# A change to a kernel

A Trainium2 kernel in raw Bass. Each change is traced through the code before it is run; then its result is given, and at the end why.

## The inputs

From the reference program:

~~~python
kernel_name = 'mk_adj_preln_d2_adj_512_f775d3'
~~~

The reference program's inputs, by name, type and shape:

~~~text
x: float32 [4096, 512]
adj: int32 [4096, 4096]
L0_gnn_W: float32 [512, 512]
L0_gnn_a_src: float32 [8, 64]
L0_gnn_a_dst: float32 [8, 64]
L1_gnn_W_self: float32 [512, 512]
L1_gnn_b_self: float32 [512]
L1_gnn_W_nb: float32 [512, 512]
L1_gnn_b_nb: float32 [512]
L1_gnn_W_comb: float32 [1024, 512]
L1_gnn_b_comb: float32 [512]
~~~

## The kernel

This version passes the check below. Parts that the changes do not touch are left out, as marked.

~~~python
import concourse.bass as bass
from concourse import mybir
from contextlib import ExitStack
F32 = mybir.dt.float32
BF16 = mybir.dt.bfloat16
FP16 = mybir.dt.float16
I32 = mybir.dt.int32
ALU = mybir.AluOpType
ACT = mybir.ActivationFunctionType
AX = mybir.AxisListType
RMAX = bass.bass_isa.ReduceOp.max
P = 128
F = 512
FC = F // P
H = 8
D = F // H
DE = D + 1
PP, PM = 3, 2
VP, VALW = PP * DE, (PP + PM) * DE
GSCALE = 2.0 ** 4
MSCALE = 2.0 ** 8
SLOPE = 0.2
EPS = 1e-5
BIG = float(2 ** 60)
IB = 1024
KB = IB // P
IB1 = 512
G = 2
LG = 4
RS, RM = 8, 4
BANKS = 8
def build(nc, x, adj, W, a_src, a_dst, W_self, b_self, W_nb, b_nb, W_comb, b_comb, out):
    N = x.shape[0]
    NT = N // P
    NB = N // IB
    NB1 = N // IB1
    NG = NT // G
    NL = NT // LG
    JQ = N // 4
    TQ = JQ // P
    TI = IB1 // P
    CB = TQ * TI * P // 1024
    def dram(name, shape, dt):
        return nc.dram_tensor(name, shape, dt, kind="Internal").ap()
    maskT = dram("maskT_dram", (N, N), BF16)
    diag_raw = dram("diag_dram", (P, NT, P), BF16)
    s_rows = dram("s_rows_dram", (NB, H, IB), F32)
    vals = dram("vals_dram", (H, P, NT, VALW), BF16)
    attn = dram("attn_dram", (NB, H, P, KB * D), F32)
    x1_self = dram("x1_self_dram", (NT, P, 2, F), F32)
    whole = ExitStack()
    with whole:
        def sem(name):
            return whole.enter_context(nc.semaphore(name))
        def sb(ctx, name, shape, dt):
            return ctx.enter_context(nc.sbuf_tensor(name, shape, dt))
        PS = whole.enter_context(nc.psum_tensor("PS", [P, BANKS, 512], F32))
        def bank16(b, dt):
            return PS[:, b, :].bitcast(dt)
        identf = sb(whole, "identf", [P, P], F32)
        identb = sb(whole, "identb", [P, P], BF16)
        d_s = sb(whole, "d_s", [P, NT, 2 * H], F32)
        deg = sb(whole, "deg", [P, NT], F32)
        rdeg = sb(whole, "rdeg", [P, NT], F32)
        a_i = sb(whole, "a_i", [P, H, NT], F32)
        c_i = sb(whole, "c_i", [P, H, NT], F32)
        bias_j = sb(whole, "bias_j", [P, NB, H, NT], F32)
        region = sb(whole, "region", [P, NT * F], F32)
        XH = region[:].rearrange("p (t f) -> p t f", t=NT)
        mt = region[:].bitcast(BF16).rearrange("p (t i) -> p t i", t=NT)
        x1 = region[:, 0:2 * KB * F].rearrange("p (e k f) -> p e k f", e=2, k=KB)
        at = region[:, 2 * KB * F:].rearrange("p (e h k d) -> p e h k d", e=2, h=H, k=KB)
        m1b = region[:, 2 * KB * F:].bitcast(BF16).rearrange("p (t i) -> p t i", t=NT)
        fused = sb(whole, "fused", [P, 2 * FC + 1, F], F32)
        dg_bf = dg_0 = fused[:, 0:NT * P // (2 * F), :].bitcast(BF16).rearrange("p k (t c) -> p (k t) c", c=P)
        dg_in0 = fused[:, FC:FC + NT * P // (2 * F), :].bitcast(I32).rearrange("p k (t c) -> p (k t) c", c=P)
        with ExitStack() as ctx:
            Wl = sb(ctx, "Wl", [P, FC, F], F32)
            WT = sb(ctx, "WT", [P, FC, F], F32)
            Wa = sb(ctx, "Wa", [P, FC, 2 * H], F32)
            a_blk = sb(ctx, "a_blk", [P, FC, 2 * H], F32)
            rstd = sb(ctx, "rstd", [P, NT], F32)
            nmr = sb(ctx, "nmr", [P, NT], F32)
            stats = sb(ctx, "stats", [P, NT, 6], F32)
            mv = sb(ctx, "mv", [P, NT, 2], F32)
            ve, sd, tmp = (sb(ctx, n, [P, NT], F32) for n in ("ve", "sd", "tmp"))
            adj_in = sb(ctx, "adj_in", [P, 2, TI, JQ], I32)
            mask = sb(ctx, "mask", [P, 2, TI, JQ], BF16)
            stage = sb(ctx, "stage", [P, 2, TQ, IB1], BF16)
            half1, half2, half3 = (sb(ctx, f"half{i}", [P, TI, JQ >> i], BF16) for i in (1, 2, 3))
            h0 = sb(ctx, "h0", [P, 2, F], F32)
            h0T = sb(ctx, "h0T", [P, 2, FC, P], F32)
            degq = sb(ctx, "degq", [P, NT, 4], F32)
            dg_T = sb(ctx, "dg_T", [P, NT, P], BF16)
            dg_in = (dg_in0, stage[:, 0].bitcast(I32).rearrange("p t (a c) -> p (t a) c", c=P))
            XP = 4
            x_in = [sem(f"x_in{i}") for i in range(XP)]
            w_in, a_in, ident_set, a_cleared, w_ps, w_copied, stats_done, var_ready, sd_ready, norm_ready = (
                sem(n) for n in ("w_in", "a_in", "ident_set", "a_cleared", "w_ps", "w_copied", "stats_done", "var_ready",
                                 "sd_ready", "norm_ready"))
            adj_ld = [sem(f"adj_ld{i}") for i in range(2)]
            stage_out = [sem(f"stage_out{i}") for i in range(2)]
            mask_ready, trans_done, stage_ready, h0_ready, h0T_ps, h0T_ready, h_ps, h_copied, ds_copied, halved, deg_done = (
                sem(n) for n in ("mask_ready", "trans_done", "stage_ready", "h0_ready", "h0T_ps", "h0T_ready", "h_ps",
                                 "h_copied", "ds_copied", "halved", "deg_done"))
            dg_ld = [sem(f"dg_ld{i}") for i in range(2)]
            dg_cast, dg_ps, dg_copied, dg_out = (sem(n) for n in ("dg_cast", "dg_ps", "dg_copied", "dg_out"))
            B_H0T, B_H, B_DS = 4, 5, 6
            def row(a, n):
                return a[:, bass.ds(n, 1), :].rearrange("p o f -> p (o f)")
            def diagonal(a, first, tiles):
                return bass.AP(tensor=a.tensor, offset=first * (P * N + P), ap=[[N, P], [P * N + P, tiles], [1, P]])
            with nc.Block() as block:
                @block.sync
                def _(sp):
                    sp.dma_start(Wl[:], W.rearrange("(c p) f -> p c f", p=P)).then_inc(w_in, 16)
                    n = NT // XP
                    for i in range(XP):
                        sp.dma_start(XH[:, i * n:(i + 1) * n, :],
                                     x[i * n * P:(i + 1) * n * P, :].rearrange("(t p) f -> p t f", p=P)).then_inc(x_in[i], 16)
                    for half in range(2):
                        sp.dma_start(dg_in[half], diagonal(adj, half * (NT // 2), NT // 2)).then_inc(dg_ld[half], 16)
                    with sp.Fori(0, NB1) as b:
                        for q in range(4):
                            sp.wait_ge(mask_ready, b * 4 + q + 1)
                            sp.dma_start(adj_in[:, q % 2],
                                         adj[bass.ds(b * IB1, IB1), q * JQ:(q + 1) * JQ].rearrange("(t p) c -> p t c", p=P)
                                         ).then_inc(adj_ld[q % 2], 16)
                @block.gpsimd
                def _(pool):
                    nc.gpsimd.memset(a_blk[:], 0.0).then_inc(a_cleared, 1)
                    nc.gpsimd.memset(identf[:], 0.0).then_inc(ident_set, 1)
                    nc.gpsimd.memset(identb[:], 0.0).then_inc(ident_set, 1)
                    pool.wait_ge(ident_set, 2)
                    for m in (identf, identb):
                        nc.gpsimd.affine_select(out=m[:], in_=m[:], compare_op=ALU.not_equal, fill=1.0, base=0,
                                                pattern=[[-1, P]], channel_multiplier=1).then_inc(ident_set, 1)
                    pool.wait_ge(dg_copied, 2)
                    pool.dma_start(diag_raw, dg_T[:]).then_inc(dg_out, 16)
                    for i in range(2):
                        pool.wait_ge(stage_out[i], 16 * 2 * NB1 + 16)
                    pool.wait_ge(dg_out, 16)
                @block.vector
                def _(dve):
                    dve.sem_inc(mask_ready, 2)
                    dve.sem_inc(h_copied, 1)
                    dve.sem_inc(ds_copied, 1)
                    dve.wait_ge(w_ps, 1)
                    nc.vector.tensor_copy(WT[:], PS[:, 0:FC, :]).then_inc(w_copied, 1)
                    for t in range(NT):
                        if t % (NT // XP) == 0:
                            dve.wait_ge(x_in[t // (NT // XP)], 16)
                        nc.vector.bn_stats(stats[:, t, :], XH[:, t, :]).then_inc(stats_done, 1)
                    for t in range(NT):
                        dve.wait_ge(stats_done, t + 1)
                        nc.vector.bn_aggr(mv[:, t, :], stats[:, t, :]).then_inc(stats_done, 1)
                    dve.wait_ge(stats_done, 2 * NT)
                    nc.vector.tensor_scalar(ve[:], mv[:, :, 1], EPS, None, ALU.add).then_inc(var_ready, 1)
                    step = [0]
                    def link(ins):
                        step[0] += 1
                        ins.then_inc(norm_ready, 1)
                        dve.wait_ge(norm_ready, step[0])
                    dve.wait_ge(sd_ready, 1)
                    link(nc.vector.reciprocal(rstd[:], sd[:]))
                    link(nc.vector.tensor_tensor(tmp[:], rstd[:], rstd[:], ALU.mult))
                    link(nc.vector.tensor_tensor(tmp[:], tmp[:], ve[:], ALU.mult))
                    link(nc.vector.tensor_scalar(tmp[:], tmp[:], -0.5, 1.5, ALU.mult, ALU.add))
                    link(nc.vector.tensor_tensor(rstd[:], rstd[:], tmp[:], ALU.mult))
                    link(nc.vector.scalar_tensor_tensor(out=nmr[:], in0=mv[:, :, 0], scalar=-1.0, in1=rstd[:],
                                                        op0=ALU.mult, op1=ALU.mult))
                    dve.wait_ge(w_ps, 2)
                    nc.vector.tensor_copy(Wa[:], PS[:, FC, 0:FC * 2 * H].rearrange("p (k h) -> p k h", k=FC)).then_inc(w_copied, 1)
                    for half in range(2):
                        dve.wait_ge(dg_ld[half], 16)
                        o = half * (NT // 2)
                        nc.vector.tensor_scalar(dg_bf[:, o:o + NT // 2, :], dg_in[half], 0.0, None, ALU.is_gt).then_inc(dg_cast, 1)
                    dve.wait_ge(dg_ps, 1)
                    v = PS[:, 0:NT // 8, :].bitcast(BF16).rearrange("p b (t c) -> p (b t) c", c=P)
                    nc.vector.tensor_copy(dg_T[:], v).then_inc(dg_copied, 1)
                    dve.wait_ge(dg_copied, 1)
                    nc.vector.tensor_tensor(dg_0[:], dg_T[:], identb[:].unsqueeze(1).to_broadcast([P, NT, P]),
                                            ALU.max).then_inc(dg_copied, 1)
                    def cast(b, q, e):
                        dve.wait_ge(adj_ld[q % 2], (e + q // 2 + 1) * 16)
                        dve.wait_ge(trans_done, (b * 4 + q + 1) * CB)
                        nc.vector.tensor_scalar(mask[:, q % 2], adj_in[:, q % 2], 0.0, None, ALU.is_gt).then_inc(mask_ready, 1)
                    def degrees(b, q):
                        n = b * 4 + q
                        dve.wait_ge(mask_ready, n + 3)
                        src = mask[:, q % 2]
                        for i, dst in enumerate((half1, half2, half3)):
                            w = JQ >> (i + 1)
                            nc.vector.tensor_tensor(dst[:], src[:, :, 0:w], src[:, :, w:2 * w], ALU.add).then_inc(halved, 1)
                            dve.wait_ge(halved, n * 3 + i + 1)
                            src = dst
                        nc.vector.tensor_reduce(degq[:, bass.ds(b * TI, TI), q:q + 1].rearrange("p t o -> p (t o)"),
                                                half3[:], AX.X, ALU.add).then_inc(deg_done, 1)
                    def products_out(b, q):
                        n = b * 4 + q
                        dve.wait_ge(h_ps, n + 1)
                        nc.vector.tensor_scalar(row(XH, n), PS[:, B_H, :], 1.0, None, ALU.mult).then_inc(h_copied, 1)
                        nc.vector.tensor_copy(row(d_s, n), PS[:, B_DS, 0:2 * H]).then_inc(ds_copied, 1)
                    def quarters(b, last):
                        for q in range(4):
                            if q < 3:
                                cast(b, q + 1, b * 2)
                            elif not last:
                                cast(b + 1, 0, b * 2 + 2)
                            degrees(b, q)
                            products_out(b, q)
                    cast(0, 0, 0)
                    with dve.Fori(0, NB1 - 1) as b:
                        quarters(b, False)
                    quarters(NB1 - 1, True)
                    dve.wait_ge(deg_done, 4 * NB1)
                    nc.vector.tensor_reduce(deg[:], degq[:], AX.X, ALU.add).then_inc(deg_done, 1)
                    dve.wait_ge(deg_done, 4 * NB1 + 1)
                    nc.vector.tensor_scalar(deg[:], deg[:], 1.0, GSCALE, ALU.max, ALU.mult).then_inc(deg_done, 1)
                    dve.wait_ge(deg_done, 4 * NB1 + 2)
                    nc.vector.reciprocal(rdeg[:], deg[:]).then_inc(deg_done, 1)
                @block.scalar
                def _(act):
                    act.wait_ge(a_cleared, 1)
                    with nc.allow_non_contiguous_dma(reason="64-element columns of the attention vectors"):
                        for h in range(H):
                            rows = slice((h % 2) * D, (h % 2 + 1) * D)
                            for o, a in ((0, a_dst), (H, a_src)):
                                act.dma_start(a_blk[rows, h // 2, o + h:o + h + 1],
                                              a[h, :].rearrange("(d o) -> d o", o=1)).then_inc(a_in, 16)
                    act.wait_ge(var_ready, 1)
                    nc.scalar.activation(sd[:], ve[:], ACT.Sqrt).then_inc(sd_ready, 1)
                    act.wait_ge(norm_ready, 6)
                    act.sem_inc(stage_ready, CB)
                    act.sem_inc(h0T_ready, 1)
                    for i in range(2):
                        act.sem_inc(stage_out[i], 16)
                    with act.Fori(0, NB1) as b:
                        for q in range(4):
                            n = b * 4 + q
                            act.wait_ge(h0T_ps, n + 1)
                            nc.scalar.activation(h0[:, q % 2], row(XH, n), ACT.Relu,
                                                 bias=nmr[:, bass.ds(n, 1)], scale=rstd[:, bass.ds(n, 1)]).then_inc(h0_ready, 1)
                            act.wait_ge(h0T_ps, n + 3)
                            nc.scalar.activation(h0T[:, q % 2], PS[:, B_H0T, :].rearrange("p (k c) -> p k c", k=FC),
                                                 ACT.Copy).then_inc(h0T_ready, 1)
                            act.wait_ge(stage_out[q % 2], (b * 2 + q // 2 + 1) * 16)
                            for c in range(CB):
                                act.wait_ge(trans_done, (n + 2) * CB + c + 1)
                                nc.scalar.activation(stage[:, q % 2, 2 * c:2 * c + 2, :],
                                                     bank16(c, BF16).rearrange("p (t i) -> p t i", t=2), ACT.Copy).then_inc(stage_ready, 1)
                            act.wait_ge(stage_ready, (n + 2) * CB)
                            act.dma_start(maskT[q * JQ:(q + 1) * JQ, bass.ds(b * IB1, IB1)].rearrange("(t p) c -> p t c", p=P),
                                          stage[:, q % 2]).then_inc(stage_out[q % 2], 16)
                @block.tensor
                def _(pe):
                    pe.wait_ge(ident_set, 4)
                    pe.wait_ge(w_in, 16)
                    for k in range(FC):
                        for c in range(FC):
                            last = nc.tensor.transpose(PS[:, k, c * P:(c + 1) * P], Wl[:, c, k * P:(k + 1) * P], identf[:])
                    last.then_inc(w_ps, 1)
                    pe.wait_ge(a_in, 32 * H)
                    for k in range(FC):
                        for c in range(FC):
                            last = nc.tensor.matmul(PS[:, FC, k * 2 * H:(k + 1) * 2 * H], Wl[:, c, k * P:(k + 1) * P], a_blk[:, c, :],
                                                    start=c == 0, stop=c == FC - 1)
                    last.then_inc(w_ps, 1)
                    pe.sem_inc(trans_done, 2 * CB)
                    pe.sem_inc(h0T_ps, 2)
                    pe.wait_ge(w_copied, 2)
                    pe.wait_ge(dg_cast, 2)
                    for t in range(NT):
                        last = nc.tensor.transpose(bank16(t // 8, BF16)[:, (t % 8) * P:(t % 8 + 1) * P], dg_bf[:, t, :], identb[:])
                    last.then_inc(dg_ps, 1)
                    pe.wait_ge(dg_copied, 1)
                    with pe.Fori(0, NB1) as b:
                        for q in range(4):
                            n = b * 4 + q
                            pe.wait_ge(mask_ready, n + 3)
                            for c in range(CB):
                                pe.wait_ge(stage_ready, n * CB + c + 1)
                                for k in range(2):
                                    for ti in range(TI):
                                        o = (k * TI + ti) * P
                                        last = nc.tensor.transpose(bank16(c, BF16)[:, o:o + P],
                                                                   mask[:, q % 2, ti, (2 * c + k) * P:(2 * c + k + 1) * P], identb[:])
                                last.then_inc(trans_done, 1)
                            pe.wait_ge(h0_ready, n + 1)
                            pe.wait_ge(h0T_ready, n + 1)
                            for k in range(FC):
                                last = nc.tensor.transpose(PS[:, B_H0T, k * P:(k + 1) * P], h0[:, q % 2, k * P:(k + 1) * P], identf[:])
                            last.then_inc(h0T_ps, 1)
                            pe.wait_ge(h_copied, n + 1)
                            pe.wait_ge(ds_copied, n + 1)
                            pe.wait_ge(h0T_ready, n + 2)
                            for k in range(FC):
                                nc.tensor.matmul(PS[:, B_H, :], h0T[:, q % 2, k, :], WT[:, k, :], start=k == 0, stop=k == FC - 1)
                            for k in range(FC):
                                last = nc.tensor.matmul(PS[:, B_DS, 0:2 * H], h0T[:, q % 2, k, :], Wa[:, k, :],
                                                        start=k == 0, stop=k == FC - 1)
                            last.then_inc(h_ps, 1)
        with ExitStack() as ctx:
            bp = sb(ctx, "bp", [P, H, NT], F32)
            bm = sb(ctx, "bm", [P, H, NT], F32)
            dc = sb(ctx, "dc", [P, H, NT], F32)
            t_i = sb(ctx, "t_i", [P, H, NT], F32)
            lk = sb(ctx, "lk", [P, H, NT], F32)
            dmax = sb(ctx, "dmax", [P, H], F32)
            dall = sb(ctx, "dall", [P, H], F32)
            s_T = sb(ctx, "s_T", [NT, H, P], F32)
            val = sb(ctx, "val", [P, 2, 2, NT, DE], F32)
            Wp = sb(ctx, "Wp", [P, FC, F], F32)
            WpT = sb(ctx, "WpT", [P, FC, F], F32)
            Wc = sb(ctx, "Wc", [P, FC, F], F32)
            bcol = sb(ctx, "bcol", [P, 2 * FC], F32)
            bwide = sb(ctx, "bwide", [P, 2 * FC, P], F32)
            bc_row = sb(ctx, "bc_row", [P, F], F32)
            sb(ctx, "clear", [P, 256], F32)
            parts = sb(ctx, "parts", [P, 2, NT, VALW], BF16)
            dmax_ready, dall_ready, small, exp_done, sT_ps, sT_ready, s_out = (
                sem(n) for n in ("dmax_ready", "dall_ready", "small", "exp_done", "sT_ps", "sT_ready", "s_out"))
            val_ready, hi_ready, rest_ready, mid_ready, minus_ready, plus_ready = (
                sem(n) for n in ("val_ready", "hi_ready", "rest_ready", "mid_ready", "minus_ready", "plus_ready"))
            parts_out = [sem(f"parts_out{i}") for i in range(2)]
            b_in, wide, fused_ps, fused_copied = (sem(n) for n in ("b_in", "wide", "fused_ps", "fused_copied"))
            wp_in = [sem(f"wp_in{i}") for i in range(2)]
            wc_in = [sem(f"wc_in{i}") for i in range(2)]
            B_W, B_BIAS = 2, 7
            d_v = d_s[:, :, 0:H].rearrange("p t h -> p h t")
            s_v = d_s[:, :, H:2 * H].rearrange("p t h -> p h t")
            dall_b = dall[:].unsqueeze(2).to_broadcast([P, H, NT])
            def part(e, i):
                p = parts[:, e, :, i * DE:(i + 1) * DE]
                return p if i < PP else p.bitcast(FP16)
            with nc.Block() as block:
                @block.sync
                def _(sp):
                    for e in range(2):
                        sp.sem_inc(parts_out[e], 16)
                    sp.dma_start(Wp[:], W_self.rearrange("(c p) f -> p c f", p=P)).then_inc(wp_in[0], 16)
                    sp.dma_start(Wc[:], W_comb[0:F, :].rearrange("(c p) f -> p c f", p=P)).then_inc(wc_in[0], 16)
                    sp.wait_ge(sT_ready, 1)
                    for b in range(NB):
                        sp.dma_start(s_rows[b].rearrange("h (k p) -> k h p", p=P), s_T[b * KB:(b + 1) * KB]).then_inc(s_out, 16)
                    for h in range(H - 1):
                        if h == 1:
                            sp.wait_ge(fused_ps, 1)
                            sp.dma_start(Wp[:], W_nb.rearrange("(c p) f -> p c f", p=P)).then_inc(wp_in[1], 16)
                        if h == 3:
                            sp.wait_ge(fused_ps, 2)
                            sp.dma_start(Wc[:], W_comb[F:2 * F, :].rearrange("(c p) f -> p c f", p=P)).then_inc(wc_in[1], 16)
                        sp.wait_ge(minus_ready, h + 1)
                        sp.wait_ge(plus_ready, h + 3)
                        sp.dma_start(vals[h], parts[:, h % 2]).then_inc(parts_out[h % 2], 16)
                    sp.wait_ge(parts_out[0], 16 + 16 * (H // 2))
                    sp.wait_ge(parts_out[1], 16 * (H // 2))
                    sp.wait_ge(s_out, 16 * NB)
                    sp.wait_ge(dg_out, 32)
                @block.gpsimd
                def _(pool):
                    pool.sem_inc(plus_ready, 2)
                    pool.dma_start(diagonal(maskT, 0, NT), dg_0).then_inc(dg_out, 16)
                    with nc.allow_non_contiguous_dma(reason="bias columns"):
                        pool.dma_start(bcol[:, 0:FC], b_self.rearrange("(c p) -> p c", p=P)).then_inc(b_in, 16)
                        pool.dma_start(bcol[:, FC:], b_nb.rearrange("(c p) -> p c", p=P)).then_inc(b_in, 16)
                    pool.dma_start(bc_row[:], b_comb.rearrange("(o f) -> o f", o=1).to_broadcast([P, F])).then_inc(b_in, 16)
                    pool.wait_ge(dmax_ready, 1)
                    nc.gpsimd.partition_all_reduce(dall[:], dmax[:], P, RMAX).then_inc(dall_ready, 1)
                    pool.wait_ge(b_in, 48)
                    nc.gpsimd.tensor_copy(bwide[:], bcol[:].unsqueeze(2).to_broadcast([P, 2 * FC, P])).then_inc(wide, 1)
                    with pool.Fori(0, H // 2) as hp:
                        for e in range(2):
                            pool.wait_ge(mid_ready, hp * 2 + e + 1)
                            nc.gpsimd.tensor_tensor(part(e, 2), val[:, e, 0], part(e, 1), ALU.subtract).then_inc(plus_ready, 1)
                @block.tensor
                def _(pe):
                    for h in range(H):
                        last = nc.tensor.transpose(PS[0:NT, h // 4, (h % 4) * P:(h % 4 + 1) * P], d_s[:, :, H + h], identf[:])
                    last.then_inc(sT_ps, 1)
                    for i in range(2):
                        pe.wait_ge(wp_in[i], 16)
                        if i:
                            pe.wait_ge(fused_copied, 2)
                        for k in range(FC):
                            for c in range(FC):
                                last = nc.tensor.transpose(PS[:, B_W + k, c * P:(c + 1) * P], Wp[:, c, k * P:(k + 1) * P], identf[:])
                        last.then_inc(fused_ps, 1)
                        pe.wait_ge(wc_in[i], 16)
                        pe.wait_ge(wide, 1)
                        for c in range(FC):
                            nc.tensor.matmul(PS[:, B_BIAS, :], bwide[:, i * FC + c, :], Wc[:, c, :],
                                             start=i == 0 and c == 0, stop=i == 1 and c == FC - 1)
                        pe.wait_ge(fused_copied, 2 * i + 1)
                        for k in range(FC):
                            for c in range(FC):
                                last = nc.tensor.matmul(PS[:, B_W + k, :], WpT[:, c, k * P:(k + 1) * P], Wc[:, c, :],
                                                        start=c == 0, stop=c == FC - 1)
                        last.then_inc(fused_ps, 1)
                @block.vector
                def _(dve):
                    step = [0]
                    def link(ins):
                        step[0] += 1
                        ins.then_inc(small, 1)
                        dve.wait_ge(small, step[0])
                    nc.vector.tensor_reduce(dmax[:], d_v, AX.X, ALU.max).then_inc(dmax_ready, 1)
                    for b in range(NB):
                        nc.vector.tensor_scalar(bias_j[:, b], d_v, BIG, None, ALU.mult)
                    dve.wait_ge(sT_ps, 1)
                    nc.vector.tensor_scalar(s_T[:], PS[0:NT, 0:2, :].rearrange("t b (h p) -> t (b h) p", p=P), BIG, None,
                                            ALU.mult).then_inc(sT_ready, 1)
                    dve.wait_ge(dall_ready, 1)
                    link(nc.vector.tensor_tensor(dc[:], d_v, dall_b, ALU.subtract))
                    link(nc.vector.tensor_tensor(t_i[:], s_v, dall_b, ALU.add))
                    link(nc.vector.scalar_tensor_tensor(out=lk[:], in0=t_i[:], scalar=SLOPE, in1=t_i[:], op0=ALU.mult, op1=ALU.max))
                    link(nc.vector.tensor_tensor(a_i[:], t_i[:], lk[:], ALU.subtract))
                    link(nc.vector.scalar_tensor_tensor(out=c_i[:], in0=t_i[:], scalar=SLOPE, in1=lk[:], op0=ALU.mult,
                                                        op1=ALU.subtract))
                    dve.wait_ge(exp_done, 4)
                    link(nc.vector.tensor_scalar(bm[:], bm[:], MSCALE, None, ALU.mult))
                    link(nc.vector.tensor_scalar(c_i[:], c_i[:], 1.0 / MSCALE, None, ALU.mult))
                    with dve.Fori(0, H // 2) as hp:
                        def value(e, s):
                            b_ = (bp, bm)[s][:, bass.ds(hp * 2 + e, 1), :].rearrange("p o t -> p (o t)")
                            nc.vector.tensor_tensor(val[:, e, s, :, 0:D], XH[:, :, bass.ds((hp * 2 + e) * D, D)],
                                                    b_.unsqueeze(2).to_broadcast([P, NT, D]), ALU.mult)
                            nc.vector.tensor_copy(val[:, e, s, :, D:DE], b_.unsqueeze(2)).then_inc(val_ready, 1)
                        def rest(e):
                            dve.wait_ge(hi_ready, hp * 4 + e * 2 + 1)
                            nc.vector.tensor_tensor(val[:, e, 0], val[:, e, 0], part(e, 0), ALU.subtract).then_inc(rest_ready, 1)
                        def minus_rest(e):
                            dve.wait_ge(hi_ready, hp * 4 + e * 2 + 2)
                            nc.vector.tensor_tensor(part(e, 4), val[:, e, 1], part(e, 3), ALU.subtract).then_inc(minus_ready, 1)
                        dve.wait_ge(plus_ready, hp * 2 + 1)
                        value(0, 0)
                        value(0, 1)
                        rest(0)
                        dve.wait_ge(plus_ready, hp * 2 + 2)
                        value(1, 0)
                        minus_rest(0)
                        value(1, 1)
                        rest(1)
                        minus_rest(1)
                    dve.wait_ge(fused_copied, 5)
                    nc.vector.tensor_tensor(fused[:, 2 * FC, :], fused[:, 2 * FC, :], bc_row[:], ALU.add).then_inc(wide, 1)
                @block.scalar
                def _(act):
                    def copied(dst, b0, banks, done):
                        act.wait_ge(fused_ps, done)
                        nc.scalar.activation(dst, PS[:, b0:b0 + banks, :], ACT.Copy).then_inc(fused_copied, 1)
                    act.wait_ge(small, 1)
                    nc.scalar.activation(bp[:], dc[:], ACT.Exp).then_inc(exp_done, 1)
                    nc.scalar.activation(bm[:], dc[:], ACT.Exp, scale=SLOPE).then_inc(exp_done, 1)
                    act.wait_ge(small, 5)
                    nc.scalar.activation(a_i[:], a_i[:], ACT.Exp).then_inc(exp_done, 1)
                    nc.scalar.activation(c_i[:], c_i[:], ACT.Exp).then_inc(exp_done, 1)
                    for hp in range(H // 2):
                        def hi(e, s):
                            act.wait_ge(val_ready, hp * 4 + e * 2 + s + 1)
                            nc.scalar.activation(part(e, s * PP), val[:, e, s], ACT.Copy).then_inc(hi_ready, 1)
                        def mid(e):
                            act.wait_ge(rest_ready, hp * 2 + e + 1)
                            nc.scalar.activation(part(e, 1), val[:, e, 0], ACT.Copy).then_inc(mid_ready, 1)
                        act.wait_ge(parts_out[0], (hp + 1) * 16)
                        hi(0, 0)
                        hi(0, 1)
                        mid(0)
                        act.wait_ge(parts_out[1], (hp + 1) * 16)
                        hi(1, 0)
                        hi(1, 1)
                        mid(1)
                        i = hp // 2
                        if hp == 1:
                            act.wait_ge(dg_out, 32)
                        if hp % 2 == 0:
                            copied(WpT[:], B_W, FC, 2 * i + 1)
                        else:
                            copied(fused[:, i * FC:(i + 1) * FC, :], B_W, FC, 2 * i + 2)
                    copied(fused[:, 2 * FC, :].unsqueeze(1), B_BIAS, 1, 4)
        m1_ld = [whole.enter_context(nc.semaphore(f"m1_ld{i}")) for i in range(2)]
        m1_dg = [whole.enter_context(nc.semaphore(f"m1_dg{i}")) for i in range(2)]
        def load_mask(sp, m1_, e, b, count):
            sp.dma_start(m1_[:], maskT[:, bass.ds(b * IB1, IB1)].rearrange("(t p) i -> p t i", p=P)).then_inc(m1_ld[e], 16)
            sp.wait_ge(m1_ld[e], count * 16)
            for ti in range(TI):
                sp.dma_start(m1_[:, bass.ds(b * TI + ti, 1), ti * P:(ti + 1) * P],
                             diag_raw[:, bass.ds(b * TI + ti, 1), :]).then_inc(m1_dg[e], 16)
        x_ld = [sem(f"x_ld{i}") for i in range(2)]
        at_ld = [sem(f"at_ld{i}") for i in range(2)]
        def load_x(sp, b, e):
            sp.dma_start(x1[:, e], x[bass.ds(b * IB, IB), :].rearrange("(k p) f -> p k f", p=P)).then_inc(x_ld[e], 16)
        def load_attention(sp, b, e):
            sp.dma_start(at[:, e].rearrange("p h k d -> p h (k d)"),
                         attn[bass.ds(b, 1)].rearrange("o h p c -> (o p) h c")).then_inc(at_ld[e], 16)
        R = NB * H
        with ExitStack() as ctx:
# ... lines 498 to 507 left out
            o_sb = sb(ctx, "o_sb", [P, KB, D], F32)
            mt_ld = [sem(f"mt_ld{i}") for i in range(2)]
            vt_ld = [sem(f"vt_ld{i}") for i in range(2)]
            srow_ld, srow_used, step_ready, mp_ready, mm_ready, bank_done, acc_ready, acc_free, join, o_out, set_up = (
                sem(n) for n in ("srow_ld", "srow_used", "step_ready", "mp_ready", "mm_ready", "bank_done",
                                 "acc_ready", "acc_free", "join", "o_out", "set_up"))
            ROUND = NG * KB
            JOIN = 7
            bias_f = bias_j[:].rearrange("p b h t -> p (b h t)")
            with nc.Block() as block:
                @block.sync
                def _(sp):
                    def load_srow(b, h):
                        r = b * H + h
                        sp.wait_ge(srow_ld, (r + 1) * 16)
                        sp.wait_ge(srow_used, r + 1)
                        sp.dma_start(srow[:, bass.ds(r % 2, 1)].rearrange("p o i -> p (o i)"),
                                     s_rows[bass.ds(b, 1), bass.ds(h, 1)].rearrange("o q i -> (o q) i").to_broadcast([P, IB])
                                     ).then_inc(srow_ld, 16)
                    def load_groups(b, h, with_mask):
                        r = b * H + h
                        for l in range(NL):
                            js = slice(l * LG, (l + 1) * LG)
                            sp.wait_ge(bank_done, r * ROUND + (l + 1) * (LG // G) * KB)
                            sp.wait_ge(vt_ld[l % 2], (r * (NL // 2) + l // 2 + 1) * 16)
                            sp.dma_start(vt[:, js, :], vals[bass.ds(h, 1), :, js, :].rearrange("o p t c -> (o p) t c")
                                         ).then_inc(vt_ld[l % 2], 16)
                            if with_mask:
                                sp.wait_ge(mt_ld[l % 2], (b * (NL // 2) + l // 2 + 1) * 16)
                                sp.dma_start(mt[:, js, :], maskT[l * LG * P:(l + 1) * LG * P, bass.ds(b * IB, IB)]
                                             .rearrange("(t p) i -> p t i", p=P)).then_inc(mt_ld[l % 2], 16)
                    for ld in (srow_ld, *vt_ld, *mt_ld):
                        sp.sem_inc(ld, 16)
                    with sp.Fori(0, NB) as b:
                        load_srow(b, 0)
                        load_groups(b, 0, True)
                        sp.wait_ge(parts_out[1], 16 + 16 * (H // 2))
                        with sp.Fori(1, H) as h:
                            load_srow(b, h)
                            load_groups(b, h, False)
                    sp.wait_ge(mm_ready, R * NG)
                    load_x(sp, 0, 0)
                    load_attention(sp, 0, 0)
# ... lines 551 to 591 left out
                def _(dve):
                    dve.sem_inc(mp_ready, RS)
                    with dve.Fori(0, NB) as b:
                        with dve.Fori(0, H) as h:
                            with dve.Fori(0, NG // RS) as c:
                                def group(u):
                                    return (b * H + h) * NG + c * RS + u, mt[:, bass.ds(c * (RS * G) + u * G, G), :]
                                def plus(u):
                                    n, m_ = group(u)
                                    l = u * G // LG
                                    dve.wait_ge(step_ready, n + 1)
                                    dve.wait_ge(mt_ld[l % 2], (b * (NL // 2) + c * (RS * G // LG // 2) + l // 2 + 2) * 16)
                                    dve.wait_ge(bank_done, ROUND - (RM - 1) * KB + n * KB)
                                    nc.vector.tensor_tensor(mp[:, u % RM], stp[:, u], m_, ALU.min).then_inc(mp_ready, 1)
                                def minus(u):
                                    n, m_ = group(u)
                                    dve.wait_ge(mp_ready, n + RS + 1)
                                    nc.vector.tensor_tensor(mm[:, u % RM], m_, mp[:, u % RM], ALU.subtract).then_inc(mm_ready, 1)
                                for u in range(0, RS, 2):
                                    plus(u)
                                    plus(u + 1)
                                    minus(u)
                                    minus(u + 1)
                @block.tensor
                def _(pe):
                    pe.sem_inc(bank_done, ROUND)
                    def group(r, c, u, opens):
                        l = u * G // LG
                        pe.wait_ge(vt_ld[l % 2], (r * (NL // 2) + c * (RM * G // LG // 2) + l // 2 + 2) * 16)
                        pe.wait_ge(mm_ready, r * NG + c * RM + u + 1)
                        for k in range(KB):
                            if opens:
                                pe.wait_ge(acc_ready, r * KB + k + 1)
                            for j in range(G):
                                v = vt[:, bass.ds(c * (RM * G) + u * G + j, 1), :].rearrange("p o c -> p (o c)")
                                first = opens and j == 0
                                nc.tensor.matmul(PS[:, k, 0:VP], mp[:, u, j, k * P:(k + 1) * P], v[:, 0:VP],
                                                 start=first, stop=not first, skip_group_check=True)
                                last = nc.tensor.matmul(PS[:, k, VP:VALW], mm[:, u, j, k * P:(k + 1) * P], v[:, VP:VALW].bitcast(FP16),
                                                        start=False, stop=True, skip_group_check=True)
                            last.then_inc(bank_done, 1)
                    with pe.Fori(0, R) as r:
                        for u in range(RM):
                            group(r, 0, u, u == 0)
                        with pe.Fori(1, NG // RM) as c:
                            for u in range(RM):
                                group(r, c, u, False)
                @block.gpsimd
                def _(pool):
                    nc.gpsimd.memset(minus1[:], -1.0).then_inc(set_up, 1)
                    pool.wait_ge(set_up, 1)
                    pool.sem_inc(acc_free, 1)
                    with pool.Fori(0, NB) as b:
                        with pool.Fori(0, H) as h:
                            r = b * H + h
                            def step(n, ins, *also):
                                ins.then_inc(join, 1)
                                pool.wait_ge(join, r * JOIN + n)
                            def rows_of(c):
                                return c[:, bass.ds(h, 1), bass.ds(b * KB, KB)].rearrange("p o k -> p (o k)").unsqueeze(2) \
                                    .to_broadcast([P, KB, DE])
                            pool.wait_ge(acc_ready, (r + 2) * KB)
                            step(1, nc.gpsimd.tensor_tensor(whole_s[:], acc[:, :, 0:PP + 1:PP, :], acc[:, :, 1:PP + 2:PP, :], ALU.add))
                            step(2, nc.gpsimd.tensor_tensor(whole_s[:, :, 0, :], whole_s[:, :, 0, :], acc[:, :, 2, :], ALU.add))
                            pool.sem_inc(acc_free, 1)
                            step(3, nc.gpsimd.tensor_tensor(whole_s[:, :, 0, :], whole_s[:, :, 0, :], rows_of(a_i), ALU.mult))
                            step(4, nc.gpsimd.tensor_tensor(whole_s[:, :, 1, :], whole_s[:, :, 1, :], rows_of(c_i), ALU.mult))
                            step(5, nc.gpsimd.tensor_tensor(joined[:], whole_s[:, :, 0, :], whole_s[:, :, 1, :], ALU.add))
                            step(6, nc.gpsimd.tensor_tensor(rden[:], joined[:, :, D], minus1[:], ALU.pow))
                            pool.wait_ge(o_out, (r + 1) * 16)
                            step(7, nc.gpsimd.tensor_tensor(o_sb[:], joined[:, :, 0:D], rden[:].unsqueeze(2).to_broadcast([P, KB, D]),
                                                            ALU.mult))
        layer1 = ExitStack()
# ... lines 665 to 667 left out
        with ExitStack() as ctx:
# ... lines 669 to 678 left out
            x1_ready, st1, sd1_ready, ln_ready, h1_ready, hT_ps, hT_ready, both_ps, self_ready, gh_ready, gl_ready = (
                sem(n) for n in ("x1_ready", "st1", "sd1_ready", "ln_ready", "h1_ready", "hT_ps", "hT_ready",
                                 "both_ps", "self_ready", "gh_ready", "gl_ready"))
            x1_out = [sem(f"x1_out{i}") for i in range(2)]
            sf_out = [sem(f"sf_out{i}") for i in range(2)]
            LN = 7
            PAIR = 2 * KB
            NPAIR = NB // 2
            with nc.Block() as block:
                @block.sync
                def _(sp):
                    def store(b, bp, e):
                        sp.wait_ge(x1_ready, (b + 1) * KB)
                        sp.dma_start(x1_self[bass.ds(b * KB, KB), :, 0, :].rearrange("k p f -> p k f"), x1[:, e]).then_inc(x1_out[e], 16)
                        for k in range(KB):
                            sp.wait_ge(self_ready, 2 + b * KB + k + 1)
                            sp.dma_start(x1_self[bass.ds(b * KB + k, 1), :, 1, :].rearrange("o p f -> (o p) f"),
                                         sf[:, k % 2]).then_inc(sf_out[k % 2], 16)
                        sp.wait_ge(x1_out[e], (bp + 2) * 16)
                    for e in range(2):
                        sp.sem_inc(x1_out[e], 16)
                        sp.sem_inc(sf_out[e], 16)
                    load_x(sp, 1, 1)
                    load_attention(sp, 1, 1)
                    load_mask(sp, m1a, 0, 0, 1)
                    with sp.Fori(0, NPAIR - 1) as bp:
                        for e in range(2):
                            store(bp * 2 + e, bp, e)
                            load_x(sp, bp * 2 + e + 2, e)
                            load_attention(sp, bp * 2 + e + 2, e)
                    for e in range(2):
                        store(NB - 2 + e, NPAIR - 1, e)
                    for e in range(2):
                        sp.wait_ge(sf_out[e], 16 * NT // 2 + 16)
                @block.vector
                def _(dve):
# ... lines 715 to 723 left out
                    def coefficients(b, e, k0=0, k1=KB):
                        ks = slice(k0, k1)
                        call = b + 1 if (k0, k1) == (0, KB) else k0 // (KB // 2)
                        dve.wait_ge(st1, b * 2 * KB + k0 + k1)
# ... lines 728 to 731 left out
                        def ln(n, ins):
                            ins.then_inc(ln_ready, 1)
                            dve.wait_ge(ln_ready, call * LN + n)
# ... lines 735 to 773 left out
                def _(act):
                    def root(call, ks=slice(0, KB)):
                        act.wait_ge(ln_ready, call * LN + 1)
                        nc.scalar.activation(sd1[:, ks], ve1[:, ks], ACT.Sqrt).then_inc(sd1_ready, 1)
                        act.wait_ge(ln_ready, (call + 1) * LN)
# ... lines 779 to 791 left out
                    def tiles(bp, last):
# ... lines 793 to 804 left out
                        high(t0 + PAIR - 1, PAIR - 1)
                    root(0, slice(0, KB // 2))
                    act.sem_inc(hT_ready, 2)
                    normalise(0, 0)
                    transposed(0, 0)
                    normalise(1, 1)
                    root(1, slice(KB // 2, KB))
                    with act.Fori(0, NPAIR - 1) as bp:
                        tiles(bp, False)
                    tiles(NPAIR - 1, True)
                @block.tensor
                def _(pe):
                    def transposes(t, k):
                        pe.wait_ge(h1_ready, t + 1)
                        pe.wait_ge(hT_ready, t + 1)
                        for c in range(FC):
                            last = nc.tensor.transpose(PS[:, k % 2, c * P:(c + 1) * P], h1[:, k % 2, c * P:(c + 1) * P], identf[:])
                        last.then_inc(hT_ps, 1)
                    def products(t, k):
                        pe.wait_ge(hT_ready, t + 3)
                        pe.wait_ge(self_ready, t + 1)
                        pe.wait_ge(gl_ready, t + 1)
                        for w_, bank in ((wsc, 2), (wnc, 4)):
                            for c in range(FC):
                                last = nc.tensor.matmul(PS[:, bank + k % 2, :], h1T[:, k % 2, c, :], w_[:, c, :], start=c == 0, stop=c == FC - 1)
                        last.then_inc(both_ps, 1)
                    pe.sem_inc(hT_ps, 2)
                    pe.sem_inc(both_ps, 2)
                    transposes(0, 0)
                    with pe.Fori(0, NB - 1) as b:
                        for k in range(KB):
                            transposes(b * KB + k + 1, k + 1)
                            products(b * KB + k, k)
                    for k in range(KB):
                        t = (NB - 1) * KB + k
                        if k < KB - 1:
                            transposes(t + 1, k + 1)
                        products(t, k)
        with ExitStack() as ctx:
            xs = sb(ctx, "xs", [P, 4, 2, F], F32)
            fin = sb(ctx, "fin", [P, 2, F], F32)
            xs_ld = [sem(f"xs_ld{i}") for i in range(TI)]
            fin_out = [sem(f"fin_out{i}") for i in range(2)]
            sum_ps, y_ready, fin_ready = (sem(n) for n in ("sum_ps", "y_ready", "fin_ready"))
            JL = 4
            with nc.Block() as block:
                @block.sync
                def _(sp):
                    load_mask(sp, m1b, 1, 1, 1)
                    with sp.Fori(0, NB1 // 2 - 1) as bp:
                        for e, m1_ in enumerate((m1a, m1b)):
                            sp.wait_ge(sum_ps, (bp * 2 + e + 1) * TI)
                            load_mask(sp, m1_, e, bp * 2 + 2 + e, bp + 2)
                @block.gpsimd
                def _(pool):
                    with pool.Fori(0, NB1) as b:
                        for ti in range(TI):
                            pool.wait_ge(fin_ready, b * TI + ti + 1)
                            pool.dma_start(xs[:, ti].rearrange("p s f -> p (s f)"),
                                           x1_self[bass.ds(b * TI + ti, 1)].rearrange("o p s f -> (o p) (s f)")).then_inc(xs_ld[ti], 16)
                @block.tensor
                def _(pe):
                    with pe.Fori(0, NB1 // 2) as bp:
                        for e, m1_ in enumerate((m1a, m1b)):
                            pe.wait_ge(m1_dg[e], (bp + 1) * 16 * TI)
                            for ti in range(TI):
                                pe.wait_ge(y_ready, (bp * 2 + e) * TI + ti + 1)
                                def tiles(j0, first, last_):
                                    for j in range(JL):
                                        for g_ in (gh, gl):
                                            ins = nc.tensor.matmul(
                                                PS[:, ti, :], m1_[:, bass.ds(j0 + j, 1), ti * P:(ti + 1) * P].rearrange("p o c -> p (o c)"),
                                                g_[:, bass.ds(j0 + j, 1), :].rearrange("p o c -> p (o c)"),
                                                start=first and j == 0 and g_ is gh, stop=last_ and j == JL - 1 and g_ is gl)
                                    return ins
                                tiles(0, True, False)
                                with pe.Fori(JL, NT - JL, JL) as j0:
                                    tiles(j0, False, False)
                                tiles(NT - JL, False, True).then_inc(sum_ps, 1)
                @block.vector
                def _(dve):
                    dve.sem_inc(fin_ready, TI)
                    dve.sem_inc(y_ready, TI)
                    with dve.Fori(0, NB1) as b:
                        for ti in range(TI):
                            t = b * TI + ti
                            dve.wait_ge(xs_ld[ti], (b + 1) * 16)
                            dve.wait_ge(fin_out[ti % 2], (b * (TI // 2) + ti // 2 + 1) * 16)
                            dve.wait_ge(sum_ps, t + 1)
                            nc.vector.scalar_tensor_tensor(out=fin[:, ti % 2], in0=PS[:, ti, :], scalar=rdeg[:, bass.ds(t, 1)],
                                                           in1=xs[:, ti, 1, :], op0=ALU.mult, op1=ALU.add).then_inc(y_ready, 1)
                            dve.wait_ge(y_ready, t + TI + 1)
                            nc.vector.scalar_tensor_tensor(out=fin[:, ti % 2], in0=fin[:, ti % 2], scalar=0.0, in1=xs[:, ti, 0, :],
                                                           op0=ALU.max, op1=ALU.add).then_inc(fin_ready, 1)
                @block.scalar
                def _(act):
                    for e in range(2):
                        act.sem_inc(fin_out[e], 16)
                    with act.Fori(0, NB1) as b:
                        for ti in range(TI):
                            t = b * TI + ti
                            act.wait_ge(fin_ready, t + TI + 1)
                            act.dma_start(out[bass.ds(t * P, P), :], fin[:, ti % 2]).then_inc(fin_out[ti % 2], 16)
                    for e in range(2):
                        act.wait_ge(fin_out[e], NT // 2 * 16 + 16)
        layer1.close()
_INS = ["x", "adj", "L0_gnn_W", "L0_gnn_a_src", "L0_gnn_a_dst", "L1_gnn_W_self", "L1_gnn_b_self",
        "L1_gnn_W_nb", "L1_gnn_b_nb", "L1_gnn_W_comb", "L1_gnn_b_comb"]
def kernel(**inputs):
# ... lines 914 to 919 left out
    for name in _INS:
        a = _np.ascontiguousarray(inputs[name])
        arrays[f"in_{name}_dram"] = a
        args.append(nc.dram_tensor(f"in_{name}_dram", a.shape, _mybir.dt.from_np(a.dtype), kind="ExternalInput").ap())
    out = nc.dram_tensor("out_0_dram", inputs["x"].shape, _mybir.dt.float32, kind="ExternalOutput").ap()
# ... lines 925 to 928 left out
~~~

## The check

Each version is built for the chip and then run in the instruction-level simulator with its race detector on. The run must end, and the outputs must be finite and agree with the reference within bounds. A version can fail by a data race, a semaphore race, a deadlock, NaN or inf, wrong values, a read of memory that it has not written, or a refusal by the build. The simulator fills memory that was never written with NaN and refuses most reads of bytes that still belong to an earlier tile.

## Change 1, to the kernel above

~~~diff
--- before.py
+++ after.py
@@ -78,6 +78,7 @@
             Wl = sb(ctx, "Wl", [P, FC, F], F32)
             WT = sb(ctx, "WT", [P, FC, F], F32)
             Wa = sb(ctx, "Wa", [P, FC, 2 * H], F32)
+            a_col = sb(ctx, "a_col", [P, 2, FC], F32)
             a_blk = sb(ctx, "a_blk", [P, FC, 2 * H], F32)
             rstd = sb(ctx, "rstd", [P, NT], F32)
             nmr = sb(ctx, "nmr", [P, NT], F32)
@@ -95,8 +96,8 @@
             dg_in = (dg_in0, stage[:, 0].bitcast(I32).rearrange("p t (a c) -> p (t a) c", c=P))
             XP = 4
             x_in = [sem(f"x_in{i}") for i in range(XP)]
-            w_in, a_in, ident_set, a_cleared, w_ps, w_copied, stats_done, var_ready, sd_ready, norm_ready = (
-                sem(n) for n in ("w_in", "a_in", "ident_set", "a_cleared", "w_ps", "w_copied", "stats_done", "var_ready",
+            w_in, a_in, a_set, ident_set, a_cleared, w_ps, w_copied, stats_done, var_ready, sd_ready, norm_ready = (
+                sem(n) for n in ("w_in", "a_in", "a_set", "ident_set", "a_cleared", "w_ps", "w_copied", "stats_done", "var_ready",
                                  "sd_ready", "norm_ready"))
             adj_ld = [sem(f"adj_ld{i}") for i in range(2)]
             stage_out = [sem(f"stage_out{i}") for i in range(2)]
@@ -145,6 +146,14 @@
                     dve.sem_inc(mask_ready, 2)
                     dve.sem_inc(h_copied, 1)
                     dve.sem_inc(ds_copied, 1)
+                    dve.wait_ge(a_cleared, 1)
+                    dve.wait_ge(a_in, 32)
+                    for i in range(2):
+                        rows = slice(i * D, (i + 1) * D)
+                        flat = a_blk[rows].rearrange("p c o -> p (c o)")
+                        for k in range(2):
+                            first, step = k * H + i, 2 * H + 2
+                            nc.vector.tensor_copy(flat[:, first:first + (FC - 1) * step + 1:step], a_col[rows, k]).then_inc(a_set, 1)
                     dve.wait_ge(w_ps, 1)
                     nc.vector.tensor_copy(WT[:], PS[:, 0:FC, :]).then_inc(w_copied, 1)
                     for t in range(NT):
@@ -221,13 +230,9 @@
                     nc.vector.reciprocal(rdeg[:], deg[:]).then_inc(deg_done, 1)
                 @block.scalar
                 def _(act):
-                    act.wait_ge(a_cleared, 1)
-                    with nc.allow_non_contiguous_dma(reason="64-element columns of the attention vectors"):
-                        for h in range(H):
-                            rows = slice((h % 2) * D, (h % 2 + 1) * D)
-                            for o, a in ((0, a_dst), (H, a_src)):
-                                act.dma_start(a_blk[rows, h // 2, o + h:o + h + 1],
-                                              a[h, :].rearrange("(d o) -> d o", o=1)).then_inc(a_in, 16)
+                    with nc.allow_non_contiguous_dma(reason="columns of the attention vectors"):
+                        for i, a in enumerate((a_dst, a_src)):
+                            act.dma_start(a_col[:, i], a.rearrange("h d -> (h d)").rearrange("(c p) -> p c", p=P)).then_inc(a_in, 16)
                     act.wait_ge(var_ready, 1)
                     nc.scalar.activation(sd[:], ve[:], ACT.Sqrt).then_inc(sd_ready, 1)
                     act.wait_ge(norm_ready, 6)
@@ -260,7 +265,7 @@
                         for c in range(FC):
                             last = nc.tensor.transpose(PS[:, k, c * P:(c + 1) * P], Wl[:, c, k * P:(k + 1) * P], identf[:])
                     last.then_inc(w_ps, 1)
-                    pe.wait_ge(a_in, 32 * H)
+                    pe.wait_ge(a_set, 4)
                     for k in range(FC):
                         for c in range(FC):
                             last = nc.tensor.matmul(PS[:, FC, k * 2 * H:(k + 1) * 2 * H], Wl[:, c, k * P:(k + 1) * P], a_blk[:, c, :],
~~~

### Trace

1. The diff, hunk by hunk.
- Hunk 1 adds SBUF buffer `a_col` of shape [P, 2, FC] fp32 in the first phase's `ctx`, before `a_blk`.
- Hunk 2 adds semaphore `a_set`.
- Hunk 3 puts waits on `a_cleared` and `a_in` into the vector block, then four `tensor_copy` from `a_col` into strided columns of `a_blk`, each incrementing `a_set`.
- Hunk 4 replaces sixteen DMAs on the scalar queue by two into `a_col`, and drops `act.wait_ge(a_cleared, 1)`.
- Hunk 5 changes the tensor block's wait from `a_in` at 32 * H to `a_set` at 4.

2. Space. The view `at` needs 2*8*8*64 = 8192 elements after the first 2*KB*F = 8192, so NT*F = 16384, giving NT = 32 and N = 4096. The whole-kernel buffers in bytes per partition are identf 512, identb 256, d_s 2048, deg and rdeg 256, a_i and c_i 2048, bias_j 4096, region 65536 and fused 18432, in all 93184. The first phase holds Wl and WT 16384, Wa 256, a_blk 256, rstd and nmr 256, stats 768, mv 256, ve/sd/tmp 384, adj_in 32768, mask 16384, stage 16384, halves 7168, h0 4096, h0T 4096, degq 512 and dg_T 8192, in all 108160, plus `a_col` at 32. The total is 201376. The Trainium skill's SBUF page puts usable space near 208 KiB = 212992, so more than 11 KiB remains.

3. Does the new buffer shift anything that a later phase relies on? The later phase has a pad, `sb(ctx, "clear", [P, 256], F32)`, and the last head's `parts` is still to be stored when that phase ends: its loop is `for h in range(H - 1)`, and a later wait asks for `parts_out[1]` at 16 + 16 * (H // 2). That placement is sensitive. `a_col` lives in the first `with ExitStack() as ctx`, which closes before the second opens, and the `whole` buffers come earlier. `parts` therefore keeps its address. Inside the first phase everything after `a_col` moves by 32 bytes, so the I32 view of `stage` remains 4-byte aligned.

4. Are there enough semaphores? All of them stay open in `whole`. The printed declarations come to 35 in phase one, 23 in phase two, 8 for the mask, x and attention loads, 15 in the attention phase, 15 in the next and 9 in the last: 105. One more is 106, against the 256 on the core, of which some are reserved, and the left-out lines cannot plausibly hold the difference.

5. The DMA source. `a.rearrange("h d -> (h d)")` makes 512 contiguous elements of an [8, 64] input, and `"(c p) -> p c"` with p = 128 gives [128, 4] with steps 1 and 128. The destination `a_col[:, i]` is [128, 4]. Shapes agree, and both sides are fp32, so no cast is asked of a hardware queue. The last source dim is strided, and the call is inside `allow_non_contiguous_dma`. That makes 512 data descriptors over 16 engines, far under 65,535 each. Element (p, c) is flat index 128c + p, that is head 2c + p // 64 and position p % 64.

6. The destination columns. For i = 0, `rows` is 0..63, and `a_col[rows, k]` holds heads 0, 2, 4, 6. For i = 1, it is 64..127, holding heads 1, 3, 5, 7. The old code wrote head h to `a_blk[rows, h // 2, o + h]`, whose flat index is 16*(h // 2) + o + h. With h = 2c + i that is 18c + i + o. The new code has step 2H + 2 = 18 and first = k*8 + i.
- i = 0, k = 0: slice 0:55:18 gives 0, 18, 36, 54. Old: h = 0 at 0, h = 2 at 16 + 2 = 18, h = 6 at 48 + 6 = 54. Equal.
- i = 0, k = 1: slice 8:63:18 gives 8, 26, 44, 62. Old a_src, h = 4: 32 + 8 + 4 = 44. Equal.
- i = 1, k = 0: slice 1:56:18 gives 1, 19, 37, 55. Old h = 7: 48 + 7 = 55. Equal.
- i = 1, k = 1: slice 9:64:18 gives 9, 27, 45, 63. Old h = 7 in a_src: 48 + 8 + 7 = 63. Equal, and 63 is the final element of the 64.

7. Is k matched to the right vector? The DMA loop enumerates `(a_dst, a_src)`, so `a_col[:, 0]` is a_dst and `a_col[:, 1]` is a_src. The old offsets were `(0, a_dst), (H, a_src)`, and `k * H` repeats them. Later `d_v` takes columns 0:H and `s_v` takes H:2H, which fits.

8. Operand rules. Each copy has one SBUF input of shape [64, 4] and an SBUF output of [64, 4], both fp32, starting on partition 0 or 64 on both sides. The partition comes from dim 0, and `"p c o -> p (c o)"` merges contiguous dims within a partition. The different-quadrant hang needs two SBUF tensor inputs; these copies have one each.

9. Could the zeroing land on top of the copied values? `nc.gpsimd.memset(a_blk[:], 0.0).then_inc(a_cleared, 1)` increments on completion, and `dve.wait_ge(a_cleared, 1)` stands before all four copies. The wait removed from the scalar block protected writes into `a_blk`; that engine's two DMAs of the attention vectors now write only `a_col`, which nobody clears. The protection has moved with the writer.

10. Does `dve.wait_ge(a_in, 32)` mean that both loads landed? Two DMAs of 16 each share `a_in`, and their sum is exactly 32. An intermediate value would be ambiguous, as the skill's DMA page warns, but only the full total of both is awaited, so every engine of both has posted. No other increment of `a_in` remains.

11. Are the four copies in conflict with each other? They run with no wait between them on one engine. Rows 0..63 carry columns {0, 18, 36, 54} and {8, 26, 44, 62}; rows 64..127 carry {1, 19, 37, 55} and {9, 27, 45, 63}. No element is written twice, and none reads `a_blk`, so no read-after-write arises that would need a semaphore.

12. The tensor engine's read. `pe.wait_ge(a_set, 4)` is met only when all four copies have completed, since each adds one. Clear and loads are ordered before it through the vector engine's waits. `Wl` remains covered by the earlier `pe.wait_ge(w_in, 16)`. The zeros outside the written columns come from the memset, so `a_blk` is fully initialised.

13. Deadlock. The scalar block issues both DMAs first with no wait, and the Pool block's first instruction is the memset, so the vector block's new waits depend on nothing from the vector engine. It then waits for `w_ps` at 1, which the tensor engine reaches from `ident_set` and `w_in` alone. The tensor engine then needs `a_set` 4, already issued by then, and raises `w_ps` to 2, awaited much later. The scalar engine's next wait, `var_ready`, still comes from the vector block after the statistics. No cycle forms.

14. Did other work lean on the removed waits? The old scalar wait ordered that queue after the first memset only. The later `Sqrt` reads `ve` behind `var_ready`, and the main loop starts behind `norm_ready` 6. The identities have `ident_set`. Nothing else read `a_in` or `a_cleared`.

15. Weighing. No fault stands after the places were followed. The riskiest new access is the strided write into `a_blk` followed by the matmul that reads it; index 18c + i + 8k reproduces the old placement, and `pe.wait_ge(a_set, 4)` closes the ordering, with `dve.wait_ge(a_cleared, 1)` and `dve.wait_ge(a_in, 32)` behind it. What doubt is left lies in how the builder takes the stepped slice and the chained rearranges. The forecast is that this version will pass.

Verdict before the run: it passes the check (chance of passing: 94 in 100).

### Result

The version passed the check.

## Why change 1 passed

A near version failed with a data race:

~~~text
RaceCondition: Serialization hazard (Pool instruction with Q7 core 0 writing SBUF partitions 64-79 then Pool instruction with Q7 core 4 writing SBUF partitions 64-79): the earlier instruction is Pool instruction #9 and engine Pool is only synchronized with Pool instructions through #5 when the current instruction issues; two Q7 cores both reading, or both writing, the same 16 SBUF partitions at the same time can corrupt data and hang the Pool engine (seen on trn2 hardware). Make the Pool engine wait for the earlier instruction's completion before it issues the current one.
Earlier instruction:
[cut]
~~~

From that version to this one:

~~~diff
--- before.py
+++ after.py
@@ -131,12 +131,4 @@
                 def _(pool):
                     nc.gpsimd.memset(a_blk[:], 0.0).then_inc(a_cleared, 1)
-                    pool.wait_ge(a_cleared, 1)
-                    pool.wait_ge(a_in, 32)
-                    for i in range(2):
-                        rows = slice(i * D, (i + 1) * D)
-                        flat = a_blk[rows].rearrange("p c o -> p (c o)")
-                        for k in range(2):
-                            first, step = k * H + i, 2 * H + 2
-                            nc.gpsimd.tensor_copy(flat[:, first:first + (FC - 1) * step + 1:step], a_col[rows, k]).then_inc(a_set, 1)
                     nc.gpsimd.memset(identf[:], 0.0).then_inc(ident_set, 1)
                     nc.gpsimd.memset(identb[:], 0.0).then_inc(ident_set, 1)
@@ -155,4 +147,12 @@
                     dve.sem_inc(h_copied, 1)
                     dve.sem_inc(ds_copied, 1)
+                    dve.wait_ge(a_cleared, 1)
+                    dve.wait_ge(a_in, 32)
+                    for i in range(2):
+                        rows = slice(i * D, (i + 1) * D)
+                        flat = a_blk[rows].rearrange("p c o -> p (c o)")
+                        for k in range(2):
+                            first, step = k * H + i, 2 * H + 2
+                            nc.vector.tensor_copy(flat[:, first:first + (FC - 1) * step + 1:step], a_col[rows, k]).then_inc(a_set, 1)
                     dve.wait_ge(w_ps, 1)
                     nc.vector.tensor_copy(WT[:], PS[:, 0:FC, :]).then_inc(w_copied, 1)
~~~

The four column copies could most easily have broken, since they touch only half the partitions: `rows = slice(i * D, (i + 1) * D)` gives 0..63, then 64..127. Here they are `nc.vector.tensor_copy(...)`, so no Q7 core runs them. The Pool queue keeps only full-width work at its start (memsets of `a_blk`, `identf`, `identb`, then `affine_select`), all starting at partition 0, so each core keeps its own 16 partitions.

In the near version the copies were `nc.gpsimd.tensor_copy`. Cores are counted from the operand's start, so a copy on 64..127 gives partitions 64-79 to core 0. The next `nc.gpsimd.memset(identf[:], 0.0)` gives them to core 4, with no wait between. The message's #5 is likely the `a_blk` memset, covered by `pool.wait_ge(a_cleared, 1)`, and #9 the fourth copy. The bytes differ; sharing the 16 partitions suffices. That rule is the message's, and the hazard is real on trn2.

On the vector engine, `dve.wait_ge(a_cleared, 1)` and `dve.wait_ge(a_in, 32)` order clear and loads before the copies, and `pe.wait_ge(a_set, 4)` orders the matmul after them. What dropping one of these waits would give is not run.

The trace in hindsight. The forecast was right. Steps 6, 9, 10 and 12 decide it: the index 18c + i + 8k, the clear, both loads at 32, and four increments of `a_set` before the matmul. Step 8 covers the copies' engine rules. Recounting gives 201376 bytes and 105 semaphores plus one, as written. Step 4 rests partly on a guess about left-out declarations. The pass settles for the builder and simulator the doubt in step 15 about the stepped slice and chained rearranges. The trace never says that placing the copies on the vector engine keeps half-width work off the Pool queue; the near run shows that this choice mattered.

To carry over. When small copies on part of the partitions are added to a kernel, check which engine runs them: on Pool, count the Q7 cores from each operand's start partition and look for a completion wait before the neighbouring instruction with a different start, even if the bytes differ.
